# A change to a kernel

A Trainium2 kernel in raw Bass. Each change is traced through the code before it is run; then its result is given, and at the end why.

## The inputs

From the reference program:

~~~python
kernel_name = 'mk_lm_tower_d1_tok_ids768_r4_295233'
~~~

The reference program's inputs, by name, type and shape:

~~~text
x: int32 [32, 256]
mask_BS_i1_0: int32 [32, 256]
L0_tok_emb_word: float32 [8000, 192]
L0_tok_emb_pos: float32 [1024, 192]
L0_tok_emb_ln_s: float32 [192]
L0_tok_emb_ln_b: float32 [192]
L0_tok_Wq: float32 [4, 192, 192]
L0_tok_bq: float32 [4, 192]
L0_tok_Wk: float32 [4, 192, 192]
L0_tok_bk: float32 [4, 192]
L0_tok_Wv: float32 [4, 192, 192]
L0_tok_bv: float32 [4, 192]
L0_tok_Wo: float32 [4, 192, 192]
L0_tok_bo: float32 [4, 192]
L0_tok_ln1_s: float32 [4, 192]
L0_tok_ln1_b: float32 [4, 192]
L0_tok_W1: float32 [4, 192, 768]
L0_tok_b1: float32 [4, 768]
L0_tok_W2: float32 [4, 768, 192]
L0_tok_b2: float32 [4, 192]
L0_tok_ln2_s: float32 [4, 192]
L0_tok_ln2_b: float32 [4, 192]
L0_attn_W_attn: float32 [192, 576]
L0_attn_b_attn: float32 [576]
L0_attn_W_proj: float32 [192, 192]
L0_attn_b_proj: float32 [192]
L0_ffn_gate_weight: float32 [16, 192]
L0_ffn_Wg: float32 [16, 768, 192]
L0_ffn_Wu: float32 [16, 768, 192]
L0_ffn_Wd: float32 [16, 192, 768]
L0_ffn_Ws_g: float32 [384, 192]
L0_ffn_Ws_u: float32 [384, 192]
L0_ffn_Ws_d: float32 [192, 384]
~~~

## The kernel

This version passes the check below. Parts that the changes do not touch are left out, as marked.

~~~python
import numpy as np
import concourse.bass as bass
from concourse import mybir
from collections import namedtuple
from contextlib import ExitStack
F32 = mybir.dt.float32
BF16 = mybir.dt.bfloat16
I32 = mybir.dt.int32
ALU = mybir.AluOpType
ACT = mybir.ActivationFunctionType
AX = mybir.AxisListType.X
P = 128
D = 192
DC = 96
NH = 12
DH = 16
S = 256
W = 64
T = S // P
# ... lines 20 to 34 left out
ST = (0, 1)
# ... lines 36 to 78 left out
    before = same & (r[:, None] < r[None, :])
# ... lines 80 to 112 left out
    def value(self, key, it, k=None):
        n = self.n[key]
        return it * n + ((n if k is None else k) + (key in self.lifted))
    def wait(self, eng, key, s, it, k=None):
        assert k != 0 or key in self.lifted, key
        eng.wait_ge(self.sem[key][s], self.value(key, it, k))
    def wait_apart(self, eng, key, s, it, k, held, held_value):
        wait_apart(eng, self.sem[key][s], self.value(key, it, k), held, held_value)
    def inc(self, ins, key, s):
        ins.then_inc(self.sem[key][s], 16 if key in ("h_in", "am_in", "h_st", "x_st", "y_st", "s_st", "xp") else 1)
def build(nc, a, out, B, L, V):
    ctx = ExitStack()
    with ctx:
# ... lines 126 to 134 left out
        ids_d = nc.dram_tensor("ids_d", [E, CAP], I32, kind="Internal").ap()
        embed(nc, a, hbuf, am_d, B, V, (L + 1) * N)
# ... lines 137 to 139 left out
def embed(nc, a, hbuf, am_d, B, V, HROWS):
    N = B * S
    NT = N // P
    G = 4
# ... lines 144 to 146 left out
    with ExitStack() as ctx:
# ... lines 148 to 207 left out
        def _(dve):
# ... lines 209 to 215 left out
            link(nc.vector.tensor_scalar(neg[:], idf[:], 0.0, float(V), ALU.is_lt, ALU.mult))
            link(nc.vector.tensor_tensor(idf[:], idf[:], neg[:], ALU.add))
            link(nc.vector.tensor_scalar(idf[:], idf[:], 0.0, float(V - 1), ALU.max, ALU.min))
# ... lines 219 to 263 left out
def tower(nc, a, hbuf, am_d, xs, sd, out, B, L):
# ... lines 265 to 268 left out
    with ExitStack() as ctx:
        sb = lambda name, shape, dt: ctx.enter_context(nc.sbuf_tensor(name, shape, dt))
        sbs = lambda name, shape, dt: [sb(f"{name}{s}", shape, dt) for s in ST]
        sem = Semaphores(nc)
        banks = [ctx.enter_context(nc.psum_tensor(f"banks{s}", [P, 4, 512], F32)) for s in ST]
        bank = [[banks[s][:, i, :] for i in range(4)] for s in ST]
        wqk = sb("wqk", [DC + 1, 2, 2 * D], F32)
        wv = sb("wv", [DC + 1, 2, D], F32)
        wo = sb("wo", [DC, 2, D], F32)
        w1 = sb("w1", [DC, 2, FF], F32)
        w2 = sb("w2", [P, FC, D], F32)
        vbo = sb("vbo", [P, D], F32)
        vec = sb("vec", [P, 5 * D], F32)
        b1 = sb("b1", [P, FC], F32)
        L1S, L1B, B2, L2S, L2B = (i * D for i in range(5))
        wide = lambda at: vec[:, at:at + D].unsqueeze(1).to_broadcast([P, T, D])
        eye = sb("eye", [P, P], F32)
        eyeb = sb("eyeb", [P, P], BF16)
        maskf = sb("maskf", [P, 4, SCOLS], F32)
        maskb = sb("maskb", [P, 4, SCOLS], BF16)
        window = sb("window", [P, T, S], F32)
        rope = sb("rope", [P, T, 3, DH], F32)
        kb_i = sb("kb_i", [P, NT], I32)
        kb = sb("kb", [P, NT + T], F32)
        amc = sb("amc", [P, NT], F32)
        half = sb("half", [P, T], F32)
        hcur = sbs("hcur", [P, T, D], F32)
        hTa = sbs("hTa", [DC + 1, 2, S], F32)
        hT = sbs("hT", [DC, 2, S], F32)
        qk = sbs("qk", [P, T, 2, NH, DH], F32)
        rem = sbs("rem", [P, T, 2, NH, DH], F32)
        vaug = sbs("vaug", [P, T, NH, 32], F32)
        stack = sbs("stack", [P, T, 2, NH, STK], BF16)
        qkT = sbs("qkT", [P, 2 * NH, S], BF16)
        qT = [x[:, 0:NH, :] for x in qkT]
        kT = [x[:, NH:2 * NH, :] for x in qkT]
        oT = sbs("oT", [P, 3 * S], F32)
        mx = sbs("mx", [P, T, NH], F32)
        rows_of = lambda c: slice(0, DC + 1 - c)
        mrow = sbs("mrow", [P, T, NH, 32], BF16)
        NPT = 8
        pT = sbs("pT", [P, NPT, SCOLS], F32)
        amb = sbs("amb", [P, S], F32)
        wam = sbs("wam", [P, T, S], F32)
        den = sbs("den", [P, T, NH], F32)
        att = sbs("att", [P, T, D], F32)
        resid = sbs("resid", [P, T, D], F32)
        h1 = sbs("h1", [P, T, D], F32)
        hout = sbs("hout", [P, T, D], F32)
        stt = sbs("stt", [P, T, 6], F32)
        mv = sbs("mv", [P, T, 2], F32)
        ve = sbs("ve", [P, T], F32)
        rstd = sbs("rstd", [P, T], F32)
        gw = sb("gw", [DC, 2, E], F32)
        xr = sbs("xr", [P, T, XROW], F32)
        sig = sbs("sig", [P, T, E], F32)
        sT = sbs("sT", [E, S], F32)
        w_qk, w_v, w_back, w_bo = sem("w_qk"), sem("w_v"), sem("w_back"), sem("w_bo")
        c_in, c_ok, kb_ok, half_ok = sem("c_in"), sem("c_ok"), sem("kb_ok"), sem("half_ok")
        common = dict(
            h_in=16, hT_ps=1, hT=1, qk_ps=2, v_ps=1, qk=2, v=1, stk=1, xp=32,
            qh=2, sc1=NH, mx=NH // 2, m=1, mT_ps=3, mT=3, sc2=NH, p=NH, pv=NH, ot=1, otT_ps=2, att=1,
            aT_ps=1, aT=1, wo_ps=1, var1=1, rstd1=1, h1=1, h1T_ps=1, h1T=1)
        ctx.callback(sem.close)
        layer_sems = Semaphores(nc)
        tok = Phase(layer_sems, dict(
            common, am_in=16, wam=1, u_ps=1, hb=2, w1_ps=3, g=FC, w2_ps=1, r2=1, var2=1, rstd2=1, h2=1,
            h_st=16, sl=TOK_STACK_LINKS, fl=MAX_LINKS, bl=TOK_BACK_LINKS), "t", ("h2", "r2", "h_st", "xp"))
        flat_tok = lambda x: x[:].rearrange("p t d -> p (t d)")
        flat_pT = lambda s: pT[s][:].rearrange("p a b -> p (a b)")
        def pe_transposes(src, dst):
            for c in range(2):
                for t in range(T):
                    last = nc.tensor.transpose(dst[0:DC, c * S + t * P:c * S + (t + 1) * P],
                                               src[:, t, c * DC:(c + 1) * DC], eye[:])
            return last
        def pe_hidden_T(ph, pe, G, F, causal):
            s = G.s
            if F:
                ph.wait(pe, "mx", F.s, F.it, 5)
            ph.wait(pe, "x0" if causal else "h_in", s, G.it)
            ph.inc(pe_transposes((h1 if causal else hcur)[s], bank[s][0]), "hT_ps", s)
        def pe_qk(ph, pe, G, F):
# ... lines 352 to 358 stand in the diff
                for c in range(2):
                    last = nc.tensor.matmul(bank[s][1 + t][:, 0:2 * D], hTa[s][rows_of(c), c, t * P:(t + 1) * P],
                                            wqk[rows_of(c), c, :], start=(c == 0), stop=(c == 1))
                ph.inc(last, "qk_ps", s)
        def pe_v(ph, pe, V, G):
            s = V.s
            if G:
                ph.wait(pe, "hT", G.s, G.it)
            if V.wv is not None:
                pe.wait_ge(w_v, V.wv)
            for t in range(T):
                for c in range(2):
                    last = nc.tensor.matmul(bank[1 - s][0][:, t * D:(t + 1) * D], hTa[s][rows_of(c), c, t * P:(t + 1) * P],
                                            wv[rows_of(c), c, :], start=(c == 0), stop=(c == 1))
            ph.inc(last, "v_ps", s)
        def pe_scores1(ph, pe, F, h, masks, qcols, causal):
            s = F.s
            if h == 0:
                ph.wait(pe, "xp", s, F.it)
                if causal:
                    ph.wait(pe, "sT", s, F.it, 0)
            if h == 3:
                ph.wait(pe, "y" if causal else "r2", s, F.it, 0)
            if h >= 4 and h % 2 == 0:
                ph.wait(pe, "mx", s, F.it, h // 2 - 1)
            dst = bank[s][h % 4]
            nc.tensor.matmul(dst[:, 0:SCOLS], eyeb[:], maskb[:, masks, :], start=True, stop=False)
            for t, (c0, f0, w) in enumerate(qcols):
# ... lines 387 to 402 stand in the diff
                ph.wait(pe, "qk", V.s, V.it)
            if h == 0 and F:
                ph.wait(pe, "v", F.s, F.it)
            if h == 0:
                ph.wait(pe, "mT", s, K.it)
            if h >= 2:
                ph.wait(pe, "p", s, K.it, h - 1)
            dst = bank[s][h % 2]
            nc.tensor.matmul(dst[:, 0:SCOLS], eyeb[:], maskb[:, masks + 1, :], start=True, stop=False)
            for t, (c0, f0, w) in enumerate(kcols):
                last = nc.tensor.matmul(dst[:, c0:c0 + w], kT[s][:, h, t * P:(t + 1) * P],
                                        qT[s][:, h, f0:f0 + w], start=False, stop=(t == T - 1))
            ph.inc(last, "sc2", s)
        def pe_products(ph, pe, K, g, kcols):
            s = K.s
            if g == 0:
                ph.wait(pe, "v", s, K.it)
            ph.wait(pe, "p", s, K.it, 4 * g + 4)
            dst = bank[s][2 + g // 2]
            at = (g % 2) * S
            (_, _, w0), (c1, f1, w1_) = kcols
            parts = [(0, 0, 0, w0), (1, c1, f1, w0 - f1), (1, c1 + w0 - f1, w0, f1 + w1_ - w0)]
            parts = [part for part in parts if part[3]]
            for n, (t, c0, f0, w) in enumerate(parts):
                for j in range(4):
                    last = nc.tensor.matmul(dst[32 * j:32 * j + 32, at + f0:at + f0 + w],
                                            vaug[s][:, t, 4 * g + j, :], pT[s][:, (4 * g + j) % NPT, c0:c0 + w],
                                            start=(n == 0), stop=(n == len(parts) - 1), tile_position=(0, 32 * j))
                    if n == len(parts) - 1:
                        ph.inc(last, "pv", s)
        def pe_unkept(ph, pe, K):
            s = K.s
            ph.wait(pe, "wam", s, K.it)
            ph.wait(pe, "p", s, K.it, NH - 1)
            for t in range(T):
                for k in range(T):
                    last = nc.tensor.matmul(
                        bank[s][0][:, t * D:(t + 1) * D], wam[s][:, k, t * P:(t + 1) * P],
                        vaug[s][:, k, :, 0:DH], start=(k == 0), stop=(k == T - 1))
            ph.inc(last, "u_ps", s)
        def pe_output(ph, pe, K):
            s = K.s
            ph.wait(pe, "ot", s, K.it)
            for t in range(T):
                for g in range(3):
                    last = nc.tensor.transpose(bank[s][1 + t][:, g * P:(g + 1) * P],
                                               oT[s][:, g * S + t * P:g * S + (t + 1) * P], eye[:])
                ph.inc(last, "otT_ps", s)
        def pe_att_T(ph, pe, K):
            ph.wait(pe, "att", K.s, K.it)
            ph.inc(pe_transposes(att[K.s], bank[K.s][3]), "aT_ps", K.s)
        def pe_project(ph, pe, K):
            s = K.s
            ph.wait(pe, "aT", s, K.it)
            if K.wb is not None:
                pe.wait_ge(w_back, K.wb)
            for t in range(T):
                for c in range(2):
                    last = nc.tensor.matmul(bank[s][1][:, t * D:(t + 1) * D], hT[s][:, c, t * P:(t + 1) * P],
                                            wo[:, c, :], start=(c == 0), stop=(c == 1))
            ph.inc(last, "wo_ps", s)
        def pe_h1_T(ph, pe, K, src):
            ph.wait(pe, "h1", K.s, K.it)
            ph.inc(pe_transposes(src[K.s], bank[K.s][3]), "h1T_ps", K.s)
        def pe_up(ph, pe, K, f):
            s = K.s
            if f == 0:
                ph.wait(pe, "h1T", s, K.it)
            for c in range(2):
                last = nc.tensor.matmul(bank[s][f // 2][:, (f % 2) * S:(f % 2 + 1) * S],
                                        w1[:, c, f * P:(f + 1) * P], hT[s][:, c, :],
                                        start=(c == 0), stop=(c == 1))
            if f % 2:
                ph.inc(last, "w1_ps", s)
        def pe_down(ph, pe, K):
            s = K.s
            for t in range(T):
                for f in range(FC):
                    if t == 0 and f in (0, FC - 2, FC - 1):
                        ph.wait(pe, "g", s, K.it, max(FC - 2, f + 1))
                    last = nc.tensor.matmul(bank[s][3][:, t * D:(t + 1) * D],
                                            flat_pT(s)[:, f * S + t * P:f * S + (t + 1) * P], w2[:, f, :],
                                            start=(f == 0), stop=(f == FC - 1))
            ph.inc(last, "w2_ps", s)
        def pe_shared_up(ph, pe, K, f):
            s = K.s
            if f == 0:
                ph.wait(pe, "h1T", s, K.it)
                for t in range(T):
                    for c in range(2):
                        last = nc.tensor.matmul(bank[s][3][:, 480 + t * E:480 + (t + 1) * E],
                                                hT[s][:, c, t * P:(t + 1) * P], gw[:, c, :],
                                                start=(c == 0), stop=(c == 1))
                ph.inc(last, "lg_ps", s)
            for side in range(2):
                for c in range(2):
                    last = nc.tensor.matmul(bank[s][f][:, side * S:(side + 1) * S],
                                            w1[:, c, side * FS + f * P:side * FS + (f + 1) * P],
                                            hT[s][:, c, :], start=(c == 0), stop=(c == 1))
            ph.inc(last, "sh_ps", s)
        def pe_shared_down(ph, pe, K):
            s = K.s
            ph.wait(pe, "sig", s, K.it)
            ph.wait(pe, "sh", s, K.it, 1)
            for t in range(T):
                last = nc.tensor.transpose(bank[s][0][0:E, t * P:(t + 1) * P], xr[s][:, t, SIG0:XROW], eye[:])
            ph.inc(last, "sT_ps", s)
            ph.wait(pe, "sh", s, K.it)
            for t in range(T):
                for f in range(FSC):
                    last = nc.tensor.matmul(bank[s][3][:, t * D:(t + 1) * D],
                                            flat_pT(s)[:, (FSC + f) * S + t * P:(FSC + f) * S + (t + 1) * P],
                                            w2[:, f, :], start=(f == 0), stop=(f == FSC - 1))
            ph.inc(last, "dn_ps", s)
        def tensor_half(ph, pe, G, V, F, K):
            causal = ph is not tok
            qcols, kcols, masks = (CAUSAL_Q, CAUSAL_K, 2) if causal else (BAND_COLS, BAND_COLS, 0)
            for i in range(NH + LEAD):
                if K and i < NH:
                    pe_scores2(ph, pe, K, V, F, i, masks, kcols)
                if F and i >= LEAD:
                    pe_scores1(ph, pe, F, i - LEAD, masks, qcols, causal)
                if K and i in PLAN.prod:
                    pe_products(ph, pe, K, PLAN.prod.index(i), kcols)
            if G:
                pe_hidden_T(ph, pe, G, F, causal)
            if K and not causal:
# ... lines 530 to 548 stand in the diff
            s = V.s
            ph.wait(act, "v_ps", s, V.it)
            if K:
                ph.wait(act, "otT_ps", K.s, K.it)
                if not causal:
                    ph.wait(act, "u_ps", K.s, K.it)
            ph.inc(nc.scalar.copy(vaug[s][:, :, :, 0:DH],
                                  bank[1 - s][0][:, 0:2 * D].rearrange("p (t h d) -> p t h d", t=T, h=NH)), "v", s)
        def act_top(ph, act, G):
            s = G.s
            ph.wait(act, "xp", s, G.it, 0)
            for t in range(T):
                ph.wait(act, "qk_ps", s, G.it, t + 1)
                ph.inc(nc.scalar.copy(stack[s][:, t].rearrange("p s h (m d) -> p (s h) m d", d=DH)[:, :, 0, :],
                                      bank[s][1 + t][:, 0:2 * D].rearrange("p (x d) -> p x d", d=DH)), "qh", s)
        def act_qk(ph, act, G):
            s = G.s
            for t in range(T):
                ph.wait(act, "qk_ps", s, G.it, t + 1)
                ph.inc(nc.scalar.copy(qk[s][:, t].rearrange("p s h d -> p (s h d)"), bank[s][1 + t][:, 0:2 * D]), "qk", s)
        def scalar_half(ph, act, G, V, F, K):
            causal = ph is not tok
            for h in range(NH):
                if K:
                    s = K.s
                    ph.wait(act, "sc2", s, K.it, h + 1)
                    if h >= NPT:
                        ph.wait(act, "pv", s, K.it, h - NPT + 1)
                    ph.inc(nc.scalar.activation(pT[s][:, h % NPT, :], bank[s][h % 2][:, 0:SCOLS], ACT.Exp,
                                                scale=SCALE), "p", s)
            if K:
                s = K.s
                ph.wait(act, "pv", s, K.it, 8)
                nc.scalar.copy(oT[s][:, 0:2 * S], bank[s][2][:])
                ph.wait(act, "pv", s, K.it)
                ph.inc(nc.scalar.copy(oT[s][:, 2 * S:3 * S], bank[s][3][:, 0:S]), "ot", s)
# ... lines 585 to 595 stand in the diff
                ph.wait(act, "h1T_ps", s, K.it)
                ph.inc(nc.scalar.copy(hT[s][:], bank[s][3][0:DC, :]), "h1T", s)
                if causal:
                    ph.wait(act, "lg_ps", s, K.it)
                    ph.inc(nc.scalar.activation(sig[s][:], bank[s][3][:, 480:512].rearrange("p (t e) -> p t e", e=E),
                                                ACT.Exp, scale=-1.0), "ex", s)
                    for f in range(FSC):
                        ph.wait(act, "sh_ps", s, K.it, f + 1)
                        ph.inc(nc.scalar.activation(flat_pT(s)[:, f * S:(f + 1) * S], bank[s][f][:, 0:S], ACT.Silu),
                               "sg", s)
                else:
                    act.wait_ge(w_back, K.wb)
                    for f in range(FC):
                        ph.wait(act, "w1_ps", s, K.it, f // 2 + 1)
                        ph.inc(nc.scalar.activation(flat_pT(s)[:, f * S:(f + 1) * S],
                                                    bank[s][f // 2][:, (f % 2) * S:(f % 2 + 1) * S],
                                                    ACT.Gelu, bias=b1[:, f:f + 1]), "g", s)
            if K and causal:
                ph.wait(act, "sT_ps", K.s, K.it)
                ph.wait(act, "s_st", K.s, K.it, 0)
                ph.inc(nc.scalar.copy(sT[K.s][:], bank[K.s][0][0:E, 0:S]), "sT", K.s)
        class Chain:
            def __init__(self, ph, dve, turn, key):
                self.ph, self.dve, self.key, self.s, self.k = ph, dve, key, turn.s, 0
                self.base = turn.it * ph.n[key]
            def link(self, fn):
                if self.k:
                    self.wait()
                self.inc(fn())
            def inc(self, ins):
                self.k += 1
                ins.then_inc(self.ph.sem[self.key][self.s], 1)
            def wait(self):
                self.dve.wait_ge(self.ph.sem[self.key][self.s], self.base + self.k)
            def wait_apart(self, held, held_value):
                wait_apart(self.dve, self.ph.sem[self.key][self.s], self.base + self.k, held, held_value)
            def end(self):
                assert self.k == self.ph.n[self.key], (self.key, self.k)
        def norm_stats(ch, x):
            nc.vector.bn_stats(stt[ch.s][:, 0, :], x[:, 0, :])
            ch.inc(nc.vector.bn_stats(stt[ch.s][:, 1, :], x[:, 1, :]))
        def norm_mean(ch):
            s = ch.s
            ch.wait_apart(c_ok, 9)
            nc.vector.bn_aggr(mv[s][:, 0, :], stt[s][:, 0, :])
            ch.inc(nc.vector.bn_aggr(mv[s][:, 1, :], stt[s][:, 1, :]))
        def norm_var(ch, key, eps):
            s = ch.s
            ch.wait()
            ch.ph.inc(nc.vector.tensor_scalar(ve[s][:], mv[s][:, :, 1], eps, None, ALU.add), key, s)
        def norm_scale(ch, it, x, dst, key, done=None, twice=False):
            s = ch.s
            ch.ph.wait(ch.dve, key, s, it)
            for t in range(T):
                last = nc.vector.tensor_scalar(dst[:, t, :], x[:, t, :], mv[s][:, t, 0:1],
                                               rstd[s][:, t:t + 1], ALU.subtract, ALU.mult)
            if twice:
                for t in range(T):
                    last = nc.vector.tensor_scalar(xr[s][:, t, D:SIG0], x[:, t, P:D], mv[s][:, t, 0:1],
                                                   rstd[s][:, t:t + 1], ALU.subtract, ALU.mult)
            ch.inc(last) if done is None else ch.ph.inc(last, done, s)
        def norm_center(ch, x, scale):
            s = ch.s
            for t in range(T):
                last = nc.vector.scalar_tensor_tensor(x[:, t, :], x[:, t, :], mv[s][:, t, 0:1], vec[:, scale:scale + D],
                                                      ALU.subtract, ALU.mult)
            ch.inc(last)
        def norm_finish(ch, it, x, key, shift, done):
            s = ch.s
            ch.ph.wait(ch.dve, key, s, it)
            ch.wait()
            for t in range(T):
                last = nc.vector.scalar_tensor_tensor(x[:, t, :], x[:, t, :], rstd[s][:, t:t + 1], vec[:, shift:shift + D],
                                                      ALU.mult, ALU.add)
            ch.ph.inc(last, done, s)
        def dve_rest(ph, dve, G):
            s = G.s
            for t in range(T):
                ph.wait(dve, "qh", s, G.it, t + 1)
                ph.inc(nc.vector.tensor_tensor(
                    rem[s][:, t].rearrange("p s h d -> p (s h) d"),
                    bank[s][1 + t][:, 0:2 * D].rearrange("p (x d) -> p x d", d=DH),
                    stack[s][:, t].rearrange("p s h (m d) -> p (s h) m d", d=DH)[:, :, 0, :], ALU.subtract), "qk", s)
        def rotary(eng, step, s, t):
            even_odd = lambda x, o: x[s][:, t].rearrange("p s h (i e) -> p (s h) i e", e=2)[:, :, :, o]
            heads = lambda x: x[s][:, t].rearrange("p s h d -> p (s h) d")
            step(lambda: eng.tensor_tensor(
                even_odd(rem, 0), even_odd(qk, 1), rope[:, t, 1, 0:8].unsqueeze(1).to_broadcast([P, 2 * NH, 8]),
                ALU.mult))
            step(lambda: eng.tensor_tensor(
                even_odd(rem, 1), even_odd(qk, 0), rope[:, t, 2, 0:8].unsqueeze(1).to_broadcast([P, 2 * NH, 8]),
                ALU.mult))
            step(lambda: eng.tensor_tensor(
                heads(qk), heads(qk), rope[:, t, 0, :].unsqueeze(1).to_broadcast([P, 2 * NH, DH]), ALU.mult))
            step(lambda: eng.tensor_tensor(heads(qk), heads(qk), heads(rem), ALU.add))
        def dve_stack(ph, dve, ch, F, kbcol, split):
            s = F.s
            flat = lambda x: x[:].rearrange("p t s h d -> p (t s h) d")
            sl = lambda i: stack[s][:].rearrange("p t s h (m d) -> p (t s h) m d", d=DH)[:, :, i, :]
            side = lambda w: stack[s][:, :, w].rearrange("p t h (m d) -> p t h m d", d=DH)
            ph.wait(dve, "qk", s, F.it)
            if split:
                ph.wait(dve, "xp", s, F.it, 0)
                ch.link(lambda: nc.vector.tensor_copy(sl(0), flat(qk[s])))
                ch.link(lambda: nc.vector.tensor_tensor(flat(rem[s]), flat(qk[s]), sl(0), ALU.subtract))
            ch.link(lambda: nc.vector.tensor_copy(sl(1), flat(rem[s])))
            ch.wait()
            nc.vector.tensor_tensor(side(0)[:, :, :, 5], rem[s][:, :, 0], side(0)[:, :, :, 1], ALU.subtract)
            nc.vector.tensor_tensor(side(1)[:, :, :, 4], rem[s][:, :, 1], side(1)[:, :, :, 1], ALU.subtract)
            for w, dst, src in ((0, 2, 0), (0, 4, 0), (0, 3, 1), (1, 3, 0), (1, 5, 0), (1, 2, 1)):
                nc.vector.tensor_copy(side(w)[:, :, :, dst], side(w)[:, :, :, src])
            ph.inc(nc.vector.tensor_copy(stack[s][:, :, 1, :, DC], kbcol.unsqueeze(2).to_broadcast([P, T, NH])),
                   "stk", s)
            ch.end()
        def dve_row_max(ph, dve, F, p, qcols):
            s = F.s
            ph.wait(dve, "sc1", s, F.it, 2 * p + 2)
            src, at = banks[s][:, 2 * (p % 2):2 * (p % 2) + 2, :], slice(2 * p, 2 * p + 2)
            if qcols is BAND_COLS:
                last = nc.vector.tensor_reduce(mx[s][:, :, at].rearrange("p t h -> p h t"),
                                               src[:, :, 0:SCOLS].rearrange("p h (t k) -> p h t k", t=T), AX, ALU.max)
            else:
                for t, (c0, _, w) in enumerate(qcols):
                    last = nc.vector.tensor_reduce(mx[s][:, t, at], src[:, :, c0:c0 + w], AX, ALU.max)
            ph.inc(last, "mx", s)
        def dve_maxima(ph, dve, ch, F):
            s = F.s
            ph.wait(dve, "mx", s, F.it)
            ch.inc(nc.vector.tensor_scalar(mx[s][:], mx[s][:], M_FLOOR, None, ALU.max))
            ch.link(lambda: nc.vector.tensor_copy(mrow[s][:, :, :, 1], mx[s][:]))
# ... lines 726 to 735 stand in the diff
        def dve_sums(ph, dve, ch, K, am):
            s = K.s
            ph.wait(dve, "otT_ps", s, K.it)
            for t in range(T):
                if am is not None:
                    last = nc.vector.tensor_scalar(den[s][:, t], o_tokens(s, t)[:, :, DH], am[:, t:t + 1], None, ALU.add)
                else:
                    last = nc.vector.tensor_copy(den[s][:, t], o_tokens(s, t)[:, :, DH])
            ch.inc(last)
            ch.link(lambda: nc.vector.reciprocal(den[s][:], den[s][:]))
        def dve_divide(ph, dve, ch, K, banded):
            s = K.s
            if not banded:
                ph.wait(dve, "y_st", s, K.it, 0)
            ch.wait()
            for t in range(T):
                last = nc.vector.tensor_tensor(att[s][:, t].rearrange("p (h d) -> p h d", d=DH), o_tokens(s, t)[:, :, 0:DH],
                                               den[s][:, t].unsqueeze(2).to_broadcast([P, NH, DH]), ALU.mult)
            if banded:
                ch.inc(last)
            else:
                ph.inc(last, "att", s)
        def dve_add_unkept(ph, dve, ch, K):
            s = K.s
            ch.wait()
            ph.wait(dve, "u_ps", s, K.it)
            ph.inc(nc.vector.tensor_tensor(flat_tok(att[s]), flat_tok(att[s]), bank[s][0][:, 0:2 * D], ALU.add), "att", s)
        def input_norm_begin(ph, dve, turn):
            ch = Chain(ph, dve, turn, "nl")
            ph.wait(dve, "h_in", turn.s, turn.it)
            norm_stats(ch, hcur[turn.s])
            norm_mean(ch)
            norm_var(ch, "var0", 1e-5)
            ch.end()
        def input_norm_end(ph, dve, turn):
            norm_scale(Chain(ph, dve, turn, "nl"), turn.it, hcur[turn.s], h1[turn.s], "rstd0", "x0")
        def vector_half(ph, dve, G, V, F, K):
            causal = ph is not tok
            qcols = CAUSAL_Q if causal else BAND_COLS
            if K:
                bc = Chain(ph, dve, K, "bl")
                normed = xr[K.s][:, :, 0:D] if causal else h1[K.s]
                summed = hout[K.s] if causal else h1[K.s]
            if F:
                for p in range(NH // 2):
                    dve_row_max(ph, dve, F, p, qcols)
                    if causal and p == 3:
                        input_norm_begin(ph, dve, F._replace(it=F.it + 1))
                    if causal and p == 4:
                        input_norm_end(ph, dve, F._replace(it=F.it + 1))
                fc = Chain(ph, dve, F, "fl")
                dve_maxima(ph, dve, fc, F)
            if K:
                dve_sums(ph, dve, bc, K, None if causal else amc[:, bass.ds(K.pair * (NST * T) + K.s * T, T)])
                dve_divide(ph, dve, bc, K, not causal)
# ... lines 791 to 797 stand in the diff
                ph.wait(dve, "hb", s, K.it, 1)
                bc.inc(nc.vector.tensor_tensor(flat_tok(summed), bank[s][1][:, 0:2 * D], flat_tok(resid[s]), ALU.add))
                if causal:
                    ph.wait(dve, "x_st", s, K.it, 0)
                bc.wait()
                norm_stats(bc, summed)
                norm_mean(bc)
                norm_var(bc, "var1", 1e-5 if causal else 1e-12)
                if causal:
                    norm_scale(bc, K.it, summed, normed, "rstd1", "h1", twice=True)
                else:
# ... lines 809 to 814 stand in the diff
                s = K.s
                ph.wait(dve, "ex", s, K.it)
                bc.link(lambda: nc.vector.tensor_scalar(sig[s][:], sig[s][:], 1.0, None, ALU.add))
                bc.wait()
                ph.inc(nc.vector.reciprocal(xr[s][:, :, SIG0:XROW], sig[s][:]), "sig", s)
                for f in range(FSC):
                    ph.wait(dve, "sg", s, K.it, f + 1)
                    ph.inc(nc.vector.tensor_tensor(flat_pT(s)[:, (FSC + f) * S:(FSC + f + 1) * S],
                                                   flat_pT(s)[:, f * S:(f + 1) * S], bank[s][f][:, S:2 * S], ALU.mult),
                           "sh", s)
            if G:
                s = G.s
                sc = Chain(ph, dve, G, "sl")
                if causal:
                    ph.wait(dve, "qk", s, G.it)
                    rotary(nc.vector, sc.link, s, 1)
                    ph.wait(dve, "rot", s, G.it)
                dve_stack(ph, dve, sc, G, kb[:, NT:NT + T] if causal else kb[:, bass.ds(G.pair * (NST * T) + s * T, T)],
                          causal)
            if F and not causal:
                s = F.s
                ph.wait(dve, "am_in", s, F.it)
                ph.inc(nc.vector.tensor_tensor(wam[s][:], window[:], amb[s][:].unsqueeze(1).to_broadcast([P, T, S]),
                                               ALU.mult), "wam", s)
            if K and causal:
                s = K.s
                ph.wait(dve, "dn_ps", s, K.it)
                ph.inc(nc.vector.tensor_tensor(flat_tok(att[s]), bank[s][3][:, 0:2 * D], flat_tok(hout[s]), ALU.add), "y", s)
            if K and not causal:
                s = K.s
                ph.wait(dve, "w2_ps", s, K.it)
                ph.wait(dve, "hb", s, K.it, 2)
                ph.wait(dve, "h_st", s, K.it, 0)
                ph.inc(nc.vector.tensor_tensor(flat_tok(hout[s]), bank[s][3][:, 0:2 * D], flat_tok(resid[s]), ALU.add), "r2", s)
                ph.wait(dve, "r2", s, K.it)
                norm_stats(bc, hout[s])
                norm_mean(bc)
                norm_var(bc, "var2", 1e-12)
                norm_center(bc, hout[s], L2S)
                norm_finish(bc, K.it, hout[s], "rstd2", L2B, "h2")
            if K:
                bc.end()
        def input_rstd(ph, pool, s, it):
            ph.wait(pool, "var0", s, it)
            ph.inc(nc.gpsimd.tensor_tensor(rstd[s][:], ve[s][:], half[:], ALU.pow), "rstd0", s)
        def pool_half(ph, pool, G, V, F, K):
            causal = ph is not tok
            if F:
                s = F.s
                pool.wait_ge(w_bo, F.wo)
                ph.wait(pool, "h_in", s, F.it)
                ph.wait(pool, "y" if causal else "h2", s, F.it, 0)
                ph.inc(nc.gpsimd.tensor_tensor(resid[s][:], hcur[s][:],
                                               vbo[:].unsqueeze(1).to_broadcast([P, T, D]), ALU.add), "hb", s)
                if causal:
                    input_rstd(ph, pool, s, F.it + 1)
            if K:
                s = K.s
                ph.wait(pool, "var1", s, K.it)
                ph.inc(nc.gpsimd.tensor_tensor(rstd[s][:], ve[s][:], half[:], ALU.pow), "rstd1", s)
            if G and causal:
                s = G.s
                ph.wait(pool, "qk", s, G.it, 1)
                rc = Chain(ph, pool, G, "rot")
                rotary(nc.gpsimd, rc.link, s, 0)
                rc.end()
            if K and not causal:
                s = K.s
                pool.wait_ge(w_back, K.wb)
                ph.wait(pool, "h1", s, K.it)
                ph.inc(nc.gpsimd.tensor_tensor(resid[s][:], h1[s][:], wide(B2), ALU.add), "hb", s)
                ph.wait(pool, "var2", s, K.it)
                ph.inc(nc.gpsimd.tensor_tensor(rstd[s][:], ve[s][:], half[:], ALU.pow), "rstd2", s)
        def turn(s, it, pair, layer):
            return Turn(s, it, pair, (layer + 1) * 16, (layer + 1) * 16, (layer + 1) * 16, (layer + 1) * 80)
        def token_layers(eng, half_of):
            half_of(tok, eng, turn(0, 0, 0, 0), None, None, None)
            half_of(tok, eng, turn(1, 0, 0, 0), turn(0, 0, 0, 0), None, None)
            half_of(tok, eng, turn(0, 1, 1, 0), turn(1, 0, 0, 0), turn(0, 0, 0, 0), None)
            with eng.Fori(0, L) as l:
# ... lines 895 to 919 left out
        def setup_dve(dve):
            dve.wait_ge(c_in, 16 * 6)
            nc.vector.tensor_copy(eyeb[:], eye[:]).then_inc(c_ok, 1)
# ... lines 923 to 927 left out
            for s in ST:
                nc.vector.memset(vaug[s][:], 0.0)
                nc.vector.memset(mrow[s][:], 0.0)
                nc.vector.memset(stack[s][:, :, :, :, DC:], 0.0).then_inc(kb_ok, 1)
            dve.wait_ge(kb_ok, 3)
            for s in ST:
                nc.vector.memset(vaug[s][:, :, :, DH:DH + 1], 1.0)
                nc.vector.memset(mrow[s][:, :, :, 0:1], 1.0)
                nc.vector.memset(stack[s][:, :, 0, :, DC:DC + 1], 1.0)
                nc.vector.memset(stack[s][:, :, 1, :, DC + 1:DC + 3], -1.0).then_inc(c_ok, 1)
            nc.vector.memset(ve[0][:], 1.0).then_inc(c_ok, 1)
            nc.vector.memset(ve[1][:], 1.0).then_inc(c_ok, 1)
            for s in ST:
                nc.vector.memset(hTa[s][DC:DC + 1], 1.0)
            nc.vector.memset(rstd[0][:], 1.0).then_inc(c_ok, 1)
            dve.wait_ge(c_ok, 9)
        with nc.Block() as block:
            @block.sync
            def _(sp):
# ... lines 947 to 962 left out
                def transposes(V, K):
                    s = V.s
                    if K:
                        sp.lower_val(tok.value("sc2", K.it))
                    tok.wait_apart(sp, "stk", s, V.it, None, c_in, 96)
# ... lines 968 to 970 left out
                    for t in range(T):
                        tok.inc(sp.dma_start_transpose(qkT[s][:, :, t * P:(t + 1) * P],
# ... lines 973 to 987 left out
                def load_back(l):
                    for dst, key in ((wo, "wo"), (w1, "w1"), (w2, "w2")):
                        sp.dma_start(dst[:], a[key][bass.ds(l, 1)].rearrange("o p c n -> (o p) c n")).then_inc(w_back, 16)
                    sp.dma_start(vec[:], a["vec"][bass.ds(l, 1), 4 * D:9 * D].to_broadcast([P, 5 * D])).then_inc(w_back, 16)
                    sp.dma_start(b1[:], a["b1"][bass.ds(l, 1)].rearrange("o p n -> (o p) n")).then_inc(w_back, 16)
                def half(V, F, K):
                    if F:
                        load_hidden(F)
                    if V:
                        transposes(V, K)
# ... lines 998 to 1069 left out
        with nc.Block() as block:
            @block.sync
            def _(sp):
# ... lines 1073 to 1076 left out
                def sync_half(ph, sp, G, V, F, K):
# ... lines 1078 to 1082 left out
                    if V:
                        s = V.s
                        if K:
                            sp.lower_val(ph.value("sc2", K.it))
                        ph.wait_apart(sp, "stk", s, V.it, None, c_in, 16 * 7)
# ... lines 1088 to 1090 left out
                        for t in range(T):
                            ph.inc(sp.dma_start_transpose(qkT[s][:, :, t * P:(t + 1) * P],
                                                          stack[s][:, t].rearrange("p w h k -> p (w h k)")), "xp", s)
                    if K:
# ... lines 1095 to 1101 left out
                        ph.inc(sp.dma_start(y_out[rows, :].rearrange("(t p) d -> p t d", p=P), att[s][:]), "y_st", s)
# ... lines 1103 to 1128 left out
def choose(nc, a, sd, ids_d, N, CAP):
# ... lines 1130 to 1134 left out
    with ExitStack() as ctx:
# ... lines 1136 to 1139 left out
        before = sb("before", [P, P], F32)
# ... lines 1141 to 1180 left out
        def _(sp):
            sp.dma_start(sc[:], sd.rearrange("e (s n) -> (e s) n", n=LEN)).then_inc(tab_in, 16)
            for dst, key in ((same, "c_same"), (before, "c_before"), (bits, "c_bits"), (iota, "c_iota"),
                             (partc, "c_part"), (tilec, "c_tile"), (eye, "c_eye")):
                sp.dma_start(dst[:], a[key]).then_inc(tab_in, 16)
            with sp.Fori(0, E // 2) as i:
                for u in range(2):
                    sp.wait_ge(idi_ok[u], i + 2)
                    dst = ids_d[bass.ds(i * 2 + u, 1), :].rearrange("o (h l) -> (o h) l", l=32)
                    sp.dma_start(dst, ids_i[u][:]).then_inc(ids_st[u], 16)
# ... lines 1191 to 1324 left out
def experts(nc, a, xs, ids_d, out, N, CAP):
    G = CAP // P
# ... lines 1327 to 1330 left out
    with ExitStack() as ctx:
# ... lines 1332 to 1344 left out
        ps_g = [ctx.enter_context(nc.psum_tensor(f"ps_g{i}", [P, 512], F32)) for i in range(2)]
        ps_u = [ctx.enter_context(nc.psum_tensor(f"ps_u{i}", [P, 512], F32)) for i in range(2)]
# ... lines 1347 to 1360 left out
        def _(sp):
            sp.dma_start(eye[:], a["c_eye"]).then_inc(eye_in, 16)
            def load(e, u):
                one = bass.ds(e, 1)
                sp.dma_start(idx[u][:], ids_d[one, :].rearrange("o (p g) -> (o p) g", g=G)).then_inc(i_in[u], 16)
                for dst, key in ((wg, "ewg"), (wu, "ewu"), (wd, "ewd")):
                    sp.dma_start(dst[u][:], a[key][one].rearrange("o p c n -> (o p) c n")).then_inc(w_in[u], 16)
# ... lines 1368 to 1455 left out
        def _(pe):
# ... lines 1457 to 1468 left out
            def gate_up(i, u):
# ... lines 1470 to 1473 left out
                def piece(n, c, top, start, stop):
# ... lines 1475 to 1480 left out
                    w, dst = ((wu, ps_u) if n % 2 else (wg, ps_g))
                    rows = slice(0, D64) if top else slice(D64, P)
                    last = nc.tensor.matmul(dst[k % 2][:], w[u][rows, c, f * P:(f + 1) * P],
# ... lines 1484 to 1527 left out
def kernel(**inputs):
# ... lines 1529 to 1534 left out
    V = tok["emb_word"].shape[0]
# ... lines 1536 to 1549 left out
    biased = np.concatenate([chunks(wqkv, DC), np.stack([bqkv, np.zeros_like(bqkv)], 1)[:, None]], 1)
    arrays = {
        "x": g["x"], "mask": g["mask_BS_i1_0"], "emb_word": tok["emb_word"], "emb_pos": tok["emb_pos"][:S],
        "emb_ln": one(np.concatenate([tok["emb_ln_s"], tok["emb_ln_b"]])),
        "wqkv": biased, "wo": chunks(wo, DC), "w1": chunks(w1, DC), "w2": chunks(w2, P), "vec": vec,
        "b1": tr(b1), "gw": chunks(tr(g["L0_ffn_gate_weight"]), DC), "ewg": last_twice(tr(g["L0_ffn_Wg"])),
# ... lines 1556 to 1566 left out
    build(nc, aps, out, B, L, V)
    r = run_bass_kernel_spmd(nc, [feed], core_ids=[0])
    return r.results[0]["out"]
~~~

## The check

Each version is built for the chip and then run in the instruction-level simulator with its race detector on. The run must end, and the outputs must be finite and agree with the reference within bounds. A version can fail by a data race, a semaphore race, a deadlock, NaN or inf, wrong values, a read of memory that it has not written, or a refusal by the build. The simulator fills memory that was never written with NaN and refuses most reads of bytes that still belong to an earlier tile.

## Change 1, to the kernel above

~~~diff
--- before.py
+++ after.py
@@ -352,7 +352,7 @@
             s = G.s
             ph.wait(pe, "hT", s, G.it)
             if F:
-                ph.wait(pe, "mT", F.s, F.it)
+                ph.wait(pe, "mx", F.s, F.it)
             if G.wqk is not None:
                 pe.wait_ge(w_qk, G.wqk)
             for t in range(T):
@@ -387,16 +387,22 @@
                 last = nc.tensor.matmul(dst[:, c0:c0 + w], qT[s][:, h, t * P:(t + 1) * P],
                                         kT[s][:, h, f0:f0 + w], start=False, stop=(t == T - 1))
             ph.inc(last, "sc1", s)
-        def pe_maxima(ph, pe, F):
+        def maxima_bank(F, f):
+            return (bank[F.s][3], bank[F.s][0], bank[1 - F.s][2])[f]
+        def pe_maxima(ph, pe, F, V, K, f):
             s = F.s
-            ph.wait(pe, "m", s, F.it)
-            for f in range(3):
-                dst = bank[s][1 + f][:].bitcast(BF16)
-                for j in range(4):
-                    for t in range(T):
-                        last = nc.tensor.transpose(dst[DC:P, j * S + t * P:j * S + (t + 1) * P],
-                                                   mrow[s][:, t, f * 4 + j, :], eyeb[:], tile_position=(0, DC))
-                ph.inc(last, "mT_ps", s)
+            if f == 0:
+                ph.wait(pe, "m", s, F.it)
+            if f == 1 and V:
+                ph.wait(pe, "v", V.s, V.it)
+            if f == 2 and K:
+                ph.wait(pe, "att", K.s, K.it)
+            dst = maxima_bank(F, f)[:].bitcast(BF16)
+            for j in range(4):
+                for t in range(T):
+                    last = nc.tensor.transpose(dst[DC:P, j * S + t * P:j * S + (t + 1) * P],
+                                               mrow[s][:, t, f * 4 + j, :], eyeb[:], tile_position=(0, DC))
+            ph.inc(last, "mT_ps", s)
         def pe_scores2(ph, pe, K, V, F, h, masks, kcols):
             s = K.s
             if h == 0 and V:
@@ -530,19 +536,24 @@
                 pe_unkept(ph, pe, K)
             if K:
                 pe_output(ph, pe, K)
-            if F:
-                pe_maxima(ph, pe, F)
+            if V:
+                pe_v(ph, pe, V, G)
             if K:
                 pe_att_T(ph, pe, K)
-            if V:
-                pe_v(ph, pe, V, G)
+            if F:
+                pe_maxima(ph, pe, F, V, K, 0)
             if K:
                 pe_project(ph, pe, K)
             if G:
                 pe_qk(ph, pe, G, F)
+            if F:
+                pe_maxima(ph, pe, F, V, K, 1)
+                pe_maxima(ph, pe, F, V, K, 2)
             if K:
                 pe_h1_T(ph, pe, K, xr if causal else h1)
                 for f in range(FSC if causal else FC):
+                    if F and f == (2 if causal else 4):
+                        ph.wait(pe, "mT", F.s, F.it)
                     (pe_shared_up if causal else pe_up)(ph, pe, K, f)
                 (pe_shared_down if causal else pe_down)(ph, pe, K)
         def act_v(ph, act, V, K, causal):
@@ -585,11 +596,11 @@
             if G:
                 ph.wait(act, "hT_ps", G.s, G.it)
                 ph.inc(nc.scalar.copy(hTa[G.s][0:DC], bank[G.s][0][0:DC, :]), "hT", G.s)
+            if V:
+                act_v(ph, act, V, K, causal)
             if K:
                 ph.wait(act, "aT_ps", s, K.it)
                 ph.inc(nc.scalar.copy(hT[s][:], bank[s][3][0:DC, :]), "aT", s)
-            if V:
-                act_v(ph, act, V, K, causal)
             if G:
                 (act_qk if causal else act_top)(ph, act, G)
             if K:
@@ -726,10 +737,10 @@
             ch.wait()
             ph.inc(nc.vector.tensor_tensor(mrow[s][:, :, :, 2], mx[s][:], mrow[s][:, :, :, 1], ALU.subtract), "m", s)
             ch.end()
-        def dve_maxima_rows(ph, dve, F):
-            for f in range(3):
+        def dve_maxima_rows(ph, dve, F, quads):
+            for f in quads:
                 ph.wait(dve, "mT_ps", F.s, F.it, f + 1)
-                ph.inc(nc.vector.tensor_copy(qkT[F.s][DC:P, f * 4:f * 4 + 4, :], bank[F.s][1 + f][DC:P, :].bitcast(BF16)),
+                ph.inc(nc.vector.tensor_copy(qkT[F.s][DC:P, f * 4:f * 4 + 4, :], maxima_bank(F, f)[DC:P, :].bitcast(BF16)),
                        "mT", F.s)
         def o_tokens(s, t):
             return bank[s][1 + t][:, 0:SCOLS].rearrange("p (h d) -> p h d", d=32)
@@ -791,7 +802,7 @@
                 if not causal:
                     dve_add_unkept(ph, dve, bc, K)
             if F:
-                dve_maxima_rows(ph, dve, F)
+                dve_maxima_rows(ph, dve, F, (0,))
             if K:
                 s = K.s
                 ph.wait(dve, "wo_ps", s, K.it)
@@ -809,6 +820,8 @@
                     dve.wait_ge(w_back, K.wb)
                     norm_center(bc, h1[s], L1S)
                     norm_finish(bc, K.it, h1[s], "rstd1", L1B, "h1")
+            if F:
+                dve_maxima_rows(ph, dve, F, (1, 2))
             if G and not causal:
                 dve_rest(ph, dve, G)
             if K and causal:
~~~

### Trace

1. Hunks in diff order.
- `pe_qk`: the wait on F changes from `mT` to `mx`. Banks written are `bank[s][1]` and `bank[s][2]`.
- `maxima_bank` is new: f=0 gives `bank[F.s][3]`, f=1 gives `bank[F.s][0]`, f=2 gives `bank[1-F.s][2]`. `pe_maxima` takes one f, with waits on `m`, `v` of V, and `att` of K.
- `tensor_half`: the order becomes v, att_T, maxima 0, project, qk, maxima 1, maxima 2, h1_T, up. A wait on `mT` stands before up f=4 (causal f=2).
- `scalar_half`: `act_v` now precedes the `aT` copy.
- `dve_maxima_rows` takes `quads` and reads the new banks. Quad 0 keeps its place; quads 1 and 2 go after `norm_finish`/`h1`.

2. Roles. The prologue has G=turn(0); then G=turn(1), V=turn(0); then G=turn(0,1), V=turn(1,0), F=turn(0,0). So G.s = F.s = s and V.s = K.s = 1-s. The next half swaps s, and the old F becomes K. For s=0 the maxima banks are [0][3], [0][0] and [1][2].

3. Does `pe_qk` overwrite scores still being read? Banks [s][1] and [s][2] held heads 1,5,9 and 2,6,10. The full `mx` value is 6 per turn, after all six pair reads. Maxima no longer use banks 1 and 2 of s. The `mx` wait is enough.

4. Quad 0 in [s][3]. Head 11 was the last score there. `ph.wait(pe, "m", s, F.it)` follows `mx` 6 through the vector chain. The next PE write to [s][3] is in the next half, behind `ph.wait(pe, "mT", s, K.it)` at h == 0 of `pe_scores2`, which the loop issues ahead of any score of the other stream. Ordered.

5. Quad 1 in [s][0]. This bank holds V's product from `bank[1 - s][0]` inside `pe_v` (there s is V.s). ACT reads it and increments `v`; maxima 1 waits for `v` of V. With V absent, `m` from quad 0 covers the score reads. The DVE read of [s][0] comes late in the half, but PE then writes only banks of 1-s, and the next half's scores2 waits for all three `mT`. Meanwhile ACT reads [s][1] and [s][2], which are different banks, so no collision arises.

6. Quad 2 in [1-s][2]. Transposed attention sits there from `pe_output`. DVE reads it in sums and divide, and `att` comes after those. Up f=4 uses `bank[s][f // 2]` = bank 2 of K.s, and `ph.wait(pe, "mT", F.s, F.it)` stands before it. Up f=0..3 use banks 0 and 1. Causal f=2 is guarded likewise. With a smaller FSC, bank 2 is next written after the following half's `mT` wait.
With K absent (third prologue half, s=0), bank [1][2] held turn(1)'s qk. DVE waits for `qk` in `dve_stack` before it reaches this half's maxima, and `m` reaches PE. Ordered.

7. Deadlock? PE: v needs `hT`; ACT gives it before `act_v`. `act_v` needs `v_ps`, `otT_ps` and `u_ps`, all issued on PE before or at v. att_T needs `att`, from DVE after `otT_ps` and `u_ps`. Maxima 0 needs `m`, issued on DVE before sums. Project needs `aT`, which ACT makes after v. Maxima 1 needs `v`. h1_T needs `h1`, before DVE's quads 1 and 2. Up f=4 needs `mT` 3, and DVE reaches it straight after `h1`. No cycle. The counts stay 3 and 3 per turn.

8. SBUF reuse. `mrow[s]` is rewritten a full turn later, and DVE itself has waited for `mT_ps` 3. Rows DC:P of the q part of `qkT[s]` were read by scores1 on PE before the transposes that raise `mT_ps`. `act_v` writes `vaug[V.s]` after `otT_ps` and `u_ps`, so K's products and unkept reads are finished. Transpose operands are unchanged: bf16 into PSUM at partition 96, in even unit-step runs.

9. att_T into [1-s][3]: `ot` covers ACT's read of that bank and `aT` follows. Project in [1-s][1] starts after `aT`, hence after `att`. Fine.

10. `pe_v` moved ahead of `pe_maxima`. It writes all 128 partitions of [F.s][0]. Who still reads that bank? `dve_row_max` for p=4 reads `banks[s][:, 0:2, :]`, heads 8 and 9, and raises `mx` to 5.
With G present, `pe_hidden_T` runs first and does `if F: ph.wait(pe, "mx", F.s, F.it, 5)`. That closes the question for full halves.

11. With G None and V, F present? `pe_v` skips its only stream wait: `if G: ph.wait(pe, "hT", G.s, G.it)`. `pe_hidden_T` is skipped too. Waits of scores1: h=8 waits `mx` 3, h=10 waits `mx` 4. So PE knows that pairs 0..3 were read, not pair 4. Remaining waits before v: scores1 has `xp`, `r2` or `y` of an earlier turn, and causal `sT`; scores2 has `mT`, `v`, `qk` of older work and `p` from ACT; products have `p` and `v` of K; unkept has `p` and `wam` of K, the latter made one half earlier; output has `ot`, from ACT, whose waits are `sc2` and `pv`, all PE. `w_v` is a weight load. None carries DVE's `mx` 5. Formerly `pe_maxima` came first and its wait on `m` gave `mx` 6; the move removed that edge.
PE's write to [s][0] is then unordered with DVE's read of head 8 there. The Trainium skill's PSUM page states that a TensorE write and a VectorE read in one bank and quadrant at once is a collision error that the chip does not arbitrate.

12. Does such a half exist? The closing halves of `token_layers` lie in left-out lines. The printed prologue never passes V without G, yet `pe_v` tests `if G:`, and draining a G→V→F→K pipeline naturally gives a half with V, F, K and no G. The half's existence is inferred, not printed.

13. Can real timing hide it? Pair 4's reduction starts after head 9's score. PE still has heads 10 and 11, unkept and the wait for `ot` ahead of v, so the read may be over in time and values would likely be right. An ordering-based detector would report it all the same.

14. Weighing: full halves are well ordered in every new bank. The one open edge is `pe_v` in the drain half against the p=4 row maximum in `bank[F.s][0]`. The forecast is a data race on that PSUM bank; the doubt is the unseen drain half.

Verdict before the run: it fails with a data race (chance of passing: 36 in 100).

### Result

The version failed with a data race.

~~~text
PsumBankConflict: PSUM bank conflict (core 0): DVE READ(banks0) and the earlier PE WRITE(banks0) both use PSUM bank 0, partitions 0-31, and nothing orders them: the earlier instruction is PE instruction #29656 and engine DVE is only synchronized with PE instructions through #29632.
Prior Instruction I-7308 :  PE Matmult out=[dt.float32@banks0_set+192:[[2048, 128], [1, 192]]] in=[dt.float32@wv_set+192:[[384, 96], [1, 192]], dt.float32@hTa1_set+384:[[512, 96], [1, 128]]] start_tensor_calc=False stop_tensor_calc=True tile_size=(128, 128) tile_position=(0, 0)  update:S[c_v_ps1]++1
Current Instruction I-6150 : DVE TensorReduce wait:S[c_sc10]>=190 out=[dt.float32@mx0_set+8:[[24, 128], [1, 2]]] in=[dt.float32@banks0_set:[[2048, 128], [512, 2], [1, 128]]] op=AluOpType.max axis=AxisListType.X 
~~~

## Trying a fix

Step 11 found it. `c_v_ps1` is V's product in a causal half without G; `mx0_set+8` is p=4, and `c_sc10>=190` is 15*12+10. A repair must supply `mx` 5 before `pe_v` when `pe_hidden_T` is skipped; `tensor_half` knows both G and F.

~~~diff
--- before.py
+++ after.py
@@ -538,4 +538,6 @@
                 pe_output(ph, pe, K)
             if V:
+                if F and not G:
+                    ph.wait(pe, "mx", F.s, F.it, 5)
                 pe_v(ph, pe, V, G)
             if K:
~~~

Count 5 follows the p=4 reduction, the last read of bank 0 before V's product. Heads 10 and 11 use banks 2 and 3. The sixth `mx` increment is ordered after the five counted on DVE, so no semaphore race arises. DVE reaches them on scores already issued by PE; the old order waited for the later `m` here, so no new cycle appears. The remaining risk is a hidden fault in later drain halves. Chance of passing: 88 in 100.

The patched version passed the check.

The pass confirms that, in the simulator, the added `mx` 5 orders `pe_v` after pair 4's read; the patched version was not run on a chip. It cures the fault and keeps the new order. The wait is added only in halves with V and F and no G; with G present, `pe_hidden_T` already waits for the same count. The forecast's "on scores already issued by PE" is incomplete: in causal halves `input_norm_begin` also waits for `h_in` first. The causal lines that issue that load are left out, so that there is no deadlock there rests on the run.

## Why change 1 failed

The Trainium skill's page "PSUM — Partial Sum Buffer" forbids a TensorE write and a VectorE read of one bank and quadrant at once: the chip raises an error and may return wrong data. Harm needs no overlap, since a `pe_v` write wholly before the reduction replaces head 8's scores. Formerly `ph.wait(pe, "m", s, F.it)` in `pe_maxima`, ahead of `pe_v`, protected the read.

The trace in hindsight. Step 11 decided it: it named the one read that PE did not know to be over. Step 12's drain half rested on left-out lines and was placed in `token_layers`; the message settles it for the causal phase only. Step 13 is false for the reported causal half in "PE still has heads 10 and 11, unkept": `pe_unkept` runs only under `if K and not causal`. Its timing comfort is also weaker there, because `input_norm_begin` makes DVE wait for `h_in` before p=4. The message names the PE write as the earlier instruction; how the two would fall on a chip stays open.

To carry over. When a PSUM writer moves ahead of a block that waits, list which reads that wait covered, and recheck each pipeline half where an optional stage, here G, is None and takes its own wait away.
